# A change to a kernel

A Trainium2 kernel in Tile for eight cores. Each change is traced through the code before it is run; then its result is given, and at the end why.

## The inputs

From the reference program:

~~~python
kernel_name = 'mk_conv_seq_d2_conv_nchw96_r2_7472c2'
~~~

The reference program's inputs, by name, type and shape, before any split over the cores:

~~~text
x: bfloat16 [8, 48, 96, 96]
L0_conv_w_f: bfloat16 [192, 96, 3, 3]
L0_conv_b_f: bfloat16 [192]
L0_conv_w_b: bfloat16 [192, 96, 3, 3]
L0_conv_b_b: bfloat16 [192]
L0_conv_w_proj: bfloat16 [48, 96]
L0_conv_gamma: bfloat16 [48]
L0_conv_beta: bfloat16 [48]
L1_conv_w_pw1: bfloat16 [288, 48]
L1_conv_bn1_g: bfloat16 [288]
L1_conv_bn1_b: bfloat16 [288]
L1_conv_bn1_m: bfloat16 [288]
L1_conv_bn1_v: bfloat16 [288]
L1_conv_w_dw: bfloat16 [288, 1, 3, 3]
L1_conv_bnd_g: bfloat16 [288]
L1_conv_bnd_b: bfloat16 [288]
L1_conv_bnd_m: bfloat16 [288]
L1_conv_bnd_v: bfloat16 [288]
L1_conv_w_pw2: bfloat16 [48, 288]
L1_conv_bn2_g: bfloat16 [48]
L1_conv_bn2_b: bfloat16 [48]
L1_conv_bn2_m: bfloat16 [48]
L1_conv_bn2_v: bfloat16 [48]
L1_conv_w_mask: bfloat16 [1, 48]
L1_conv_b_mask: bfloat16 [1]
L1_conv_w_sal: bfloat16 [288, 48]
L1_conv_b_sal: bfloat16 [288]
~~~

## The kernel

This version passes the check below.

~~~python
import concourse.bass as bass
import concourse.tile as tile
from concourse import mybir
from concourse.libnrt import PhysicalAddress, get_dma_mask_from_physical, logical_to_physical_core_id
BF = mybir.dt.bfloat16
F16 = mybir.dt.float16
F32 = mybir.dt.float32
ACTF = mybir.ActivationFunctionType
ALU = mybir.AluOpType
AX = mybir.AxisListType
N_CORES = 8
C = 48
H = 96
W = 96
WP = W + 2
HID = 288
KC = 3
CK = HID // KC
NPAIR = H // 2
NP1 = NPAIR + 1
NG = 9
GC = 16
BIG = 1.0e30
TOPK = 144
def input_shard_spec():
    return {"x": (("core_a", "core_b", "hbm"), None, None, None)}
def kernel(tc, ins, outs):
    nc = tc.nc
    out = outs[0]
    ins = {k: v[:] for k, v in ins.items()}
    out = out[:]
    x = ins["x"][0]
    from contextlib import ExitStack
    with ExitStack() as es:
        const = es.enter_context(tc.sbuf_pool(name="const", bufs=1))
        big = es.enter_context(tc.sbuf_pool(name="big", bufs=1))
        EL = 24 * 5 * W
        ebuf = [big.tile([128, EL], BF, name=f"ebuf{c}") for c in range(2)]
        ebuf += [big.tile([128, 24 * 4 * W], BF, name="ebuf2"), big.tile([128, 24 * 2 * W], BF, name="ebuf3")]
        xs = ebuf[0][:, 0:H * WP].rearrange("p (a b) -> p a b", b=WP)
        hs = ebuf[1][:, 0:H * WP].bitcast(F16).rearrange("p (a b) -> p a b", b=WP)
        Y = big.tile([128, NP1, W], F32, name="Y")
        X1 = big.tile([128, NP1, WP], F16, name="X1")
        XP = big.tile([128, NP1, W], BF, name="XP")
        Wx = const.tile([128, 3, 4, 128], BF, name="Wx")
        Wh = const.tile([128, 3, 4, 128], BF, name="Wh")
        ident = const.tile([128, 128], BF, name="ident")
        identh = const.tile([128, 128], F16, name="identh")
        ones = const.tile([128, 128], BF, name="ones")
        wraw = []
        for d, nm in enumerate(("L0_conv_w_f", "L0_conv_w_b")):
            t = const.tile([96, 2, 96, 9], BF, name=f"wraw{d}")
            for g in range(2):
                eng = nc.sync if g == 0 else nc.scalar
                eng.dma_start(out=t[:, g], in_=ins[nm][g * 96:(g + 1) * 96].rearrange("o i a b -> o i (a b)"))
            wraw.append(t)
        nc.vector.memset(ones[:], 1.0)
        prime = const.tile([128, 1], F16, name="prime")
        nc.scalar.activation(prime[:], ones[:, 0:1], ACTF.Sigmoid)
        nc.gpsimd.affine_select(out=ident[:], in_=ones[:], pattern=[[-1, 128]],
                                compare_op=ALU.is_equal, fill=0.0, base=0, channel_multiplier=1)
        CH = ((0, 4), (4, 16), (16, 40), (40, 96))
        def xprep(eng, t0, t1):
            for p0 in (32, 96):
                eng.memset(xs[p0:p0 + 32, t0:t1, :], 1.0)
            eng.memset(xs[:, t0:t1, 0:1], 0.0)
            eng.memset(xs[:, t0:t1, WP - 1:WP], 0.0)
        def xload(t0, t1):
            nc.sync.dma_start(out=xs[0:C, t0:t1, 1:W + 1], in_=x[:, t0:t1, :])
            nc.scalar.dma_start(out=xs[64:64 + C, t0:t1, 1:W + 1], in_=x[:, ::-1, :][:, t0:t1, :])
        xprep(nc.vector, *CH[0])
        xload(*CH[0])
        nc.vector.memset(Wx[:], 0.0)
        for d, nm in enumerate(("L0_conv_b_f", "L0_conv_b_b")):
            eng = nc.sync if d == 0 else nc.scalar
            eng.dma_start(out=Wx[48:49, 1, :, d * 64:d * 64 + C],
                          in_=ins[nm].rearrange("(o g c) -> o g c", o=1, g=4))
        nc.gpsimd.memset(Wh[:], 0.0)
        nc.gpsimd.memset(hs[:, :, 0:1], 0.0)
        nc.gpsimd.memset(hs[:, :, WP - 1:WP], 0.0)
        nc.vector.tensor_copy(identh[:], ident[:])
        for ch in CH[1:]:
            xprep(nc.gpsimd, *ch)
            xload(*ch)
        with tc.psum_pool(name="ptr", bufs=2) as ptr:
            wu = ptr.tile([128, 128], F32, name="wu", tag="wu")
            for _ in range(34):
                nc.tensor.matmul(wu[:], lhsT=ones[:], rhs=ones[:], start=True, stop=True)
            for part, dst in ((0, Wx), (1, Wh)):
                pt = ptr.tile([128, 3, 192], BF, name="pt")
                for d in range(2):
                    for k in range(3):
                        for g in range(2):
                            nc.tensor.transpose(
                                pt[d * 64:d * 64 + C, k, g * 96:(g + 1) * 96],
                                wraw[d][:, g, part * C:(part + 1) * C, 3 + k],
                                ident[0:96, 0:96])
                for d in range(2):
                    o = dst[d * 64:d * 64 + C, :, :, d * 64:d * 64 + C]
                    i = pt[d * 64:d * 64 + C].rearrange("p k (g c) -> p k g c", g=4)
                    if d == 0 or part == 1:
                        nc.vector.tensor_copy(o, i)
                    else:
                        nc.scalar.copy(o, i)
        gpool = es.enter_context(tc.sbuf_pool(name="gpool", bufs=2))
        stats = const.tile([128, NPAIR, 6], F32, name="stats")
        PL = const.tile([128, 4, 128], BF, name="PL")
        prm = const.tile([CK, 8, KC], BF, name="prm")
        w1r = const.tile([CK, KC, 48], BF, name="w1r")
        wdr = const.tile([CK, KC, 9], BF, name="wdr")
        wsr = const.tile([CK, KC, 64], BF, name="wsr")
        w2r = const.tile([48, HID], BF, name="w2r")
        w2s = const.tile([48, HID], BF, name="w2s")
        po = const.tile([128, 6], BF, name="po")
        wm = const.tile([128, 1], BF, name="wm")
        w1s = const.tile([CK, KC, 2, 64], BF, name="w1s")
        DR = const.tile([CK, KC, 58], F16, name="DR")
        WS = const.tile([128, HID], F32, name="WS")
        L1C = const.tile([128, NG, 2, GC], BF, name="L1C")
        W2C = const.tile([96, NG, 128], F16, name="W2C")
        LW = const.tile([128, 64], BF, name="LW")
        wm2 = const.tile([128, 2], BF, name="wm2")
        T3 = const.tile([96, 96], BF, name="T3")
        PS = const.tile([128, 2, 64], F32, name="PS")
        identf = const.tile([128, 128], F32, name="identf")
        wp = const.tile([48, 96], BF, name="wp")
        mhalf = const.tile([128, KC], F32, name="mhalf")
        t2c = const.tile([128, 1], F32, name="t2c")
        gneg = const.tile([128, 1], F32, name="gneg")
        epst = const.tile([128, 2], F32, name="epst")
        Lt = const.tile([CK, KC, HID], BF, name="Lt")
        iof = const.tile([CK, NG, 8, GC], BF, name="iof")
        ioi = const.tile([CK, NG * GC], mybir.dt.int32, name="ioi")
        BM = const.tile([128, 3, 3, 2], F16, name="BM")
        DEL = const.tile([128, GC], F16, name="DEL")
        em = const.tile([128, 2, 4], F32, name="em")
        e01 = const.tile([128, 2], F32, name="e01")
        R = big.tile([128, 16, 3, W], F16, name="R")
        mk = big.tile([128, 16, 3, W], BF, name="mk")
        NMt = const.tile([98, WP], F16, name="NMt")
        Mt = const.tile([96, 98], BF, name="Mt")
        Mv = const.tile([96, 2, NP1], BF, name="Mv")
        Ms = const.tile([96, 98], BF, name="Ms")
        def setup_pool():
            g = nc.gpsimd
            g.memset(ebuf[0][:, H * WP:], 0.0)
            g.memset(ebuf[1][:, H * WP:], 0.0)
            g.memset(ebuf[2][:], 0.0)
            g.memset(ebuf[3][:], 0.0)
            for t in (PL, wsr, po, wm, wm2, w1s, LW, L1C, W2C, XP, Mt, Mv):
                g.memset(t[:], 0.0)
            g.dma_start(out=wp[:], in_=ins["L0_conv_w_proj"])
            g.memset(X1[:], 0.0)
            for p0, s0 in ((32, 1), (96, 0)):
                g.memset(XP[p0:p0 + 32, s0:s0 + NPAIR, :], 1.0)
            g.dma_start(out=XP[0:C, 1:NP1, :], in_=x[:, 1::2, :])
            g.dma_start(out=XP[64:64 + C, 0:NPAIR, :], in_=x[:, 0::2, :])
            g.memset(mhalf[:], -0.5)
            g.memset(NMt[:], 1.0)
            g.memset(R[:], 0.0)
            g.memset(Lt[:], 1.0)
            g.memset(BM[:], 1.0)
            g.memset(em[:], 1.0)
            g.dma_start(out=w2r[:], in_=ins["L1_conv_w_pw2"])
            names = ("bn1_g", "bn1_b", "bn1_m", "bn1_v", "bnd_g", "bnd_b", "bnd_m", "bnd_v")
            for j, n in enumerate(names):
                g.dma_start(out=prm[:, j, :], in_=ins["L1_conv_" + n].rearrange("(k p) -> p k", p=CK),
                            allow_slow_non_contiguous=True)
            g.dma_start(out=w1r[:], in_=ins["L1_conv_w_pw1"].rearrange("(k p) c -> p k c", p=CK))
            g.dma_start(out=wsr[:, :, 0:48], in_=ins["L1_conv_w_sal"].rearrange("(k p) c -> p k c", p=CK))
            g.dma_start(out=wsr[:, :, 48:49], in_=ins["L1_conv_b_sal"].rearrange("(k p o) -> p k o", p=CK, o=1),
                        allow_slow_non_contiguous=True)
            g.dma_start(out=wdr[:], in_=ins["L1_conv_w_dw"].rearrange("(k p) o a b -> p k (o a b)", p=CK))
            for hf in range(2):
                b0 = hf * 64
                for j, n in enumerate(("L0_conv_gamma", "L0_conv_beta", "L1_conv_bn2_g", "L1_conv_bn2_b",
                                       "L1_conv_bn2_m", "L1_conv_bn2_v")):
                    g.dma_start(out=po[b0:b0 + 48, j:j + 1], in_=ins[n].rearrange("(p o) -> p o", o=1),
                                allow_slow_non_contiguous=True)
                g.dma_start(out=wm[b0:b0 + 48, :], in_=ins["L1_conv_w_mask"].rearrange("o p -> p o"),
                            allow_slow_non_contiguous=True)
                g.dma_start(out=wm[b0 + 48:b0 + 49, :], in_=ins["L1_conv_b_mask"].rearrange("(p o) -> p o", o=1))
            def fold(name, gg, b, m, v, shape):
                p, n = shape
                sd = const.tile(shape, F32, name=name + "sd")
                s = const.tile(shape, F32, name=name + "s")
                t = const.tile(shape, F32, name=name + "t")
                g.tensor_scalar(sd[:], v, 1e-5, None, op0=ALU.add)
                g.tensor_tensor(sd[:], sd[:], mhalf[0:p, 0:n], op=ALU.pow)
                g.tensor_tensor(s[:], gg, sd[:], op=ALU.mult)
                g.tensor_tensor(t[:], m, s[:], op=ALU.mult)
                g.tensor_tensor(t[:], b, t[:], op=ALU.subtract)
                return s, t
            s1, t1 = fold("f1", prm[:, 0], prm[:, 1], prm[:, 2], prm[:, 3], [CK, KC])
            sdw, tdw = fold("fd", prm[:, 4], prm[:, 5], prm[:, 6], prm[:, 7], [CK, KC])
            s2, t2 = fold("f2", po[:, 2:3], po[:, 3:4], po[:, 4:5], po[:, 5:6], [128, 1])
            for h in range(2):
                for k in range(KC):
                    g.tensor_scalar(w1s[:, k, h, 0:48], w1r[:, k, :], s1[:, k:k + 1], None, op0=ALU.mult)
                g.tensor_copy(w1s[:, :, h, 48:49], t1[:].rearrange("p (k o) -> p k o", o=1))
                g.memset(w1s[:, :, h, 49:50], -BIG)
            g.tensor_scalar(w2s[:], w2r[:], s2[0:48, :], None, op0=ALU.mult)
            g.tensor_copy(t2c[:], t2[:])
            g.memset(epst[:, 0:1], 0.0)
            g.memset(epst[:, 1:2], 1e-5)
            g.tensor_scalar(gneg[:], po[:, 0:1], -1.0, None, op0=ALU.mult)
            for k in range(KC):
                g.tensor_scalar(DR[:, k, 0:9], wdr[:, k, :], sdw[:, k:k + 1], None, op0=ALU.mult)
            g.tensor_copy(DR[:, :, 9:10], tdw[:].rearrange("p (k o) -> p k o", o=1))
            for hf in range(2):
                b0 = hf * 64
                g.tensor_copy(LW[b0:b0 + 64, :], wm[b0:b0 + 64, :].broadcast_to([64, 64]))
                g.tensor_copy(wm2[b0:b0 + 64, hf:hf + 1], wm[b0:b0 + 64, :])
            g.tensor_copy(identf[:], ident[:])
            for hf in range(2):
                b0 = hf * 64
                for j in range(2):
                    g.tensor_scalar(PS[b0:b0 + 64, j, :], identf[b0:b0 + 64, b0:b0 + 64], 1.0 / 16, None, op0=ALU.mult)
            for sg_, b in ((1, 1), (-1, 1)):
                src = ones[0:96, 0:96] if sg_ == 1 else T3[:]
                g.affine_select(out=T3[:], in_=src, pattern=[[sg_, 96]], compare_op=ALU.is_ge, fill=0.0, base=b,
                                channel_multiplier=-sg_)
            for k in range(KC):
                g.affine_select(out=Lt[:, k, :], in_=Lt[:, k, :], pattern=[[-1, HID]], compare_op=ALU.is_ge, fill=0.0,
                                base=CK * k - 1, channel_multiplier=1)
            g.iota(ioi[:], pattern=[[1, NG * GC]], base=0, channel_multiplier=0)
            g.tensor_copy(iof[:], ioi[:].rearrange("p (g o c) -> p g o c", o=1, c=GC).broadcast_to([CK, NG, 8, GC]))
            g.affine_select(out=BM[:], in_=BM[:], pattern=[[-16, 3], [-16, 3], [-48, 2]], compare_op=ALU.is_ge, fill=0.0, base=0,
                            channel_multiplier=1)
            g.affine_select(out=BM[:], in_=BM[:], pattern=[[16, 3], [16, 3], [48, 2]], compare_op=ALU.is_ge, fill=0.0, base=15,
                            channel_multiplier=-1)
            g.affine_select(out=em[:], in_=em[:], pattern=[[-16, 2], [-32, 4]], compare_op=ALU.is_ge, fill=0.0, base=0,
                            channel_multiplier=1)
            g.affine_select(out=em[:], in_=em[:], pattern=[[16, 2], [32, 4]], compare_op=ALU.is_ge, fill=0.0, base=15,
                            channel_multiplier=-1)
            g.tensor_tensor(e01[:], em[:, :, 0], em[:, :, 1], op=ALU.add)
            g.tensor_tensor(e01[:], e01[:], em[:, :, 2], op=ALU.add)
            g.tensor_tensor(e01[:], e01[:], em[:, :, 3], op=ALU.add)
            g.tensor_tensor(DEL[:], ident[:, 0:GC], ident[:, GC:2 * GC], op=ALU.add)
            for r in range(2, 8):
                g.tensor_tensor(DEL[:], DEL[:], ident[:, r * GC:(r + 1) * GC], op=ALU.add)
        setup_pool()
        xps = const.tile([128, 2], F32, name="xps")
        with tc.psum_pool(name="pg", bufs=1) as pg, tc.psum_pool(name="pc", bufs=2) as pcp, \
                tc.psum_pool(name="py", bufs=2) as pyp, \
                tc.manual_schedule(engines={mybir.EngineType.PE, mybir.EngineType.Activation, mybir.EngineType.DVE}):
            def bg_proj():
                pt = pyp.tile([128, 2, 48], BF, name="ptl", tag="y")
                nc.tensor.transpose(pt[0:48, 0, :], wp[:, 0:48], ident[0:48, 0:48])
                nc.tensor.transpose(pt[64:112, 0, :], wp[:, 48:96], ident[0:48, 0:48])
                for j in range(2):
                    nc.vector.tensor_copy(PL[0:48, 2 * j, 64 * j:64 * j + 48], pt[0:48, 0, :])
                    nc.vector.tensor_copy(PL[64:112, 2 * j + 1, 64 * j:64 * j + 48], pt[64:112, 0, :])
            def bg_ws(hf):
                b0 = hf * 64
                def f():
                    pt = pyp.tile([128, HID], BF, name="ptr", tag="y")
                    for k in range(KC):
                        nc.tensor.transpose(pt[b0:b0 + 64, k * CK:(k + 1) * CK], wsr[:, k, :], ident[0:CK, 0:CK])
                    nc.vector.tensor_copy(WS[b0:b0 + 64, :], pt[b0:b0 + 64, :])
                return f
            def bg_w2():
                pt = pyp.tile([CK, KC, 48], BF, name="ptw", tag="y")
                for k in range(KC):
                    nc.tensor.transpose(pt[:, k, :], w2s[:, k * CK:(k + 1) * CK], ident[0:48, 0:48])
                nc.vector.tensor_copy(DR[:, :, 10:58], pt[:])
            def bg_xs(j):
                def f():
                    o = gpool.tile([128, NP1 * W // 16], BF, name="xjunk")
                    nc.vector.tensor_scalar(o[:], XP[:].rearrange("p a b -> p (a b)")[:, j * 294:(j + 1) * 294], 1.0, 0.0,
                                            op0=ALU.mult, op1=ALU.add, accum_out=xacc[:, j:j + 1])
                return f
            xacc = const.tile([128, 16], F32, name="xacc")
            bg = {24: bg_proj, 42: bg_ws(0), 43: bg_ws(1), 44: bg_w2}
            for j in range(16):
                bg[25 + j] = bg_xs(j)
            GI, GF, GG, GO = 0, 1, 2, 3
            psg = [pg.tile([128, W], F32, name=f"ps{g}") for g in range(4)]
            def xpart(t, g):
                for k in range(3):
                    nc.tensor.matmul(psg[g][:], lhsT=Wx[:, k, g, :], rhs=xs[:, t, k:k + W],
                                     start=(k == 0), stop=(t == 0 and k == 2))
            def hpart(t, g):
                if t > 0:
                    for k in range(3):
                        nc.tensor.matmul(psg[g][:], lhsT=Wh[:, k, g, :], rhs=hs[:, t - 1, k:k + W],
                                         start=False, stop=(k == 2))
            def slot(p):
                if p == 0:
                    return 64, 128, 0
                if p == NPAIR:
                    return 0, 64, 0
                return 0, 128, p
            def yproj_mm(p):
                mm = []
                if p > 0:
                    mm += [(0, 2 * p - 1), (1, H - 2 * p)]
                if p < NPAIR:
                    mm += [(2, 2 * p), (3, H - 1 - 2 * p)]
                yp = pyp.tile([128, W], F32, name="yp", tag="y")
                for i, (w, r) in enumerate(mm):
                    nc.tensor.matmul(yp[:], lhsT=PL[:, w, :], rhs=hs[:, r, 1:W + 1], start=(i == 0), stop=(i == len(mm) - 1))
                return yp
            def yproj_ev(p, yp):
                lo, hi, s = slot(p)
                nc.scalar.copy(Y[:, p, :], yp[:])
                nc.vector.bn_stats(stats[lo:hi, s, :], yp[lo:hi])
            ysched = {49: [24], 95: [47, 1]}
            for t in range(50, 94, 2):
                ysched[t + 1] = [t // 2]
                ysched[t + 2] = [NPAIR - t // 2]
            for g in (GF, GI, GG, GO):
                xpart(0, g)
            cprev = None
            for t in range(H):
                acts = {}
                for g in (GF, GI, GG, GO):
                    hpart(t, g)
                    a_ = gpool.tile([128, W], F16, name=f"a{g}")
                    nc.scalar.activation(a_[:], psg[g][:], ACTF.Tanh if g == GG else ACTF.Sigmoid)
                    acts[g] = a_
                v = gpool.tile([128, W], F16, name="v")
                u = gpool.tile([128, W], F16, name="u")
                if t > 0:
                    nc.vector.tensor_tensor(v[:], acts[GF][:], cprev[:], op=ALU.mult)
                nc.vector.tensor_tensor(u[:], acts[GI][:], acts[GG][:], op=ALU.mult)
                cn = pcp.tile([128, W], F32, name="cn")
                if t + 1 < H:
                    for g in (GF, GI):
                        xpart(t + 1, g)
                if t > 0:
                    nc.tensor.matmul(cn[:], lhsT=identh[:], rhs=v[:], start=True, stop=False)
                nc.tensor.matmul(cn[:], lhsT=identh[:], rhs=u[:], start=(t == 0), stop=True)
                if t + 1 < H:
                    for g in (GG, GO):
                        xpart(t + 1, g)
                yps = [(p, yproj_mm(p)) for p in ysched.get(t, [])]
                if t < 12:
                    for _ in range(2):
                        wu = pyp.tile([128, W], F32, name="wu2", tag="y")
                        nc.tensor.matmul(wu[:], lhsT=ones[:], rhs=ones[:, 0:W], start=True, stop=True)
                th = gpool.tile([128, W], F16, name="th")
                nc.scalar.activation(th[:], cn[:], ACTF.Tanh)
                nc.vector.tensor_tensor(hs[:, t, 1:W + 1], acts[GO][:], th[:], op=ALU.mult)
                for p, yp in yps:
                    yproj_ev(p, yp)
                cprev = cn
                if t in bg:
                    bg[t]()
            for p in (NPAIR, 0):
                yproj_ev(p, yproj_mm(p))
            nc.vector.tensor_reduce(xps[:, 0:1], xacc[:], axis=AX.X, op=ALU.add)
        NBL = (5, 5, 4, 2)
        BS = (0, 5, 10, 14)
        NCHK = len(NBL)
        MB = max(NBL)
        def x1row(row):
            return (0, (row + 1) // 2) if row % 2 else (1, row // 2)
        mv = const.tile([128, 2], F32, name="mv")
        nc.vector.bn_aggr(mv[:], stats[:].rearrange("p a b -> p (a b)"))
        mine = const.tile([128, 2], F32, name="mine")
        every = const.tile([128, 8, 2], F32, name="every")
        nc.vector.tensor_copy(mine[:, 0:1], mv[:, 0:1])
        nc.vector.scalar_tensor_tensor(mine[:, 1:2], mv[:, 0:1], mv[:, 0:1], mv[:, 1:2], op0=ALU.mult, op1=ALU.add)
        with tc.collective(replica_groups=[list(range(8))], shared_outs=[every[:]], sems=1) as cc:
            (recv,) = cc.sems
            cc.remote_dma_broadcast_einops(every[:], mine[:], remote_sem=recv, repeat="R p f -> S p R f")
            cc.wait_inc(recv, 16, acquire=[every[:]])
        tot = const.tile([128, 2], F32, name="tot")
        nc.vector.tensor_reduce(tot[:], every[:].rearrange("p r f -> p f r"), axis=AX.X, op=ALU.add)
        ms = const.tile([128, 2], F32, name="ms")
        var = const.tile([128, 1], F32, name="var")
        m2 = const.tile([128, 1], F32, name="m2")
        av = const.tile([128, 1], F32, name="av")
        bv = const.tile([128, 1], F32, name="bv")
        r16 = big.tile([128, NP1, W], F16, name="r16")
        psx = const.tile([128, 5], F32, name="psx")
        prep = const.tile([128, 128], F32, name="prep")
        pool_s = const.tile([128, 1], F32, name="pool_s")
        sg = const.tile([128, HID], F32, name="sg")
        scol = const.tile([CK, KC], F32, name="scol")
        junk = const.tile([CK, 6, HID], BF, name="junk")
        rk = const.tile([CK, 2, KC], F32, name="rk")
        rank = const.tile([CK, KC], F32, name="rank")
        Sel = const.tile([CK, KC, NG, 8, GC], F16, name="Sel")
        W9 = const.tile([128, NG, 10], F16, name="W9")
        tdb = const.tile([128, NG], F32, name="tdb")
        Wt = const.tile([128, 3, NG, 3, 6], F16, name="Wt")
        D = const.tile([128, NG, 3, 6, GC], F16, name="D")
        def dwband(g):
            nc.vector.tensor_tensor(
                D[:, g].rearrange("p d r c -> p (d r) c"),
                Wt[:, 0, g].rearrange("p d (r o) -> p (d r) o", o=1).broadcast_to([128, 18, GC]),
                DEL[:].rearrange("p (o c) -> p o c", o=1).broadcast_to([128, 18, GC]), op=ALU.mult)
        pz = es.enter_context(tc.psum_pool(name="pz", bufs=1))
        hp = es.enter_context(tc.sbuf_pool(name="hp", bufs=4))
        mp = es.enter_context(tc.sbuf_pool(name="mp", bufs=2))
        evs = [ebuf[c][:, 0:8 * 3 * NBL[c] * W].rearrange("p (r f) -> p r f", r=N_CORES) for c in range(NCHK)]
        ET = mybir.EngineType
        with tc.manual_schedule(engines={ET.PE, ET.Activation, ET.DVE}):
            pst = pz.tile([128, 2], F32, name="pst", tag="b0")
            nc.tensor.matmul(pst[:], lhsT=PS[:].rearrange("p a b -> p (a b)"), rhs=tot[:], start=True, stop=True)
            nc.vector.tensor_tensor(ms[:], pst[:], epst[:], op=ALU.add)
            nc.vector.scalar_tensor_tensor(var[:], ms[:, 0:1], ms[:, 0:1], ms[:, 1:2], op0=ALU.mult, op1=ALU.subtract)
            nc.vector.tensor_scalar(var[:], var[:], -1.0, 1e-5, op0=ALU.mult, op1=ALU.max)
            nc.gpsimd.tensor_tensor(var[:], var[:], mhalf[:, 0:1], op=ALU.pow)
            nc.vector.tensor_tensor(m2[:], gneg[:], var[:], op=ALU.mult)
            nc.vector.tensor_tensor(av[:], po[:, 0:1], var[:], op=ALU.mult)
            nc.vector.scalar_tensor_tensor(bv[:], ms[:, 0:1], m2[:], po[:, 1:2], op0=ALU.mult, op1=ALU.add)
            ml = pz.tile([96, NP1, 2], F32, name="ml", tag="b1")
            CHX = ((0, 1), (48, 49), (1, 17), (17, 33), (33, 48))
            def mlmm(l, h):
                for p in range(l, h):
                    nc.tensor.matmul(ml[:, p, :], lhsT=X1[:, p, 1:W + 1], rhs=wm2[:], start=True, stop=True)
            def x1add(l, h):
                nc.vector.tensor_tensor(X1[:, l:h, 1:W + 1], r16[:, l:h, :], XP[:, l:h, :], op=ALU.add)
            for c, (l, h) in enumerate(CHX):
                nc.scalar.activation(r16[:, l:h, :], Y[:, l:h, :], ACTF.Relu, bias=bv[:], scale=av[:],
                                     accum_out=psx[:, c:c + 1])
                if c == len(CHX) - 1:
                    break
                x1add(l, h)
                if c == 1:
                    nc.vector.memset(psx[0:64, 0:1], 0.0)
                    nc.vector.memset(psx[64:128, 1:2], 0.0)
                mlmm(l, h)
            nc.vector.tensor_reduce(pool_s[:], psx[:], axis=AX.X, op=ALU.add)
            nc.vector.tensor_tensor(pool_s[:], pool_s[:], xps[:, 0:1], op=ALU.add)
            nc.vector.tensor_scalar(prep[:], pool_s[:].broadcast_to([128, 128]), 1.0 / (H * W), None, op0=ALU.mult)
            zp = pz.tile([128, HID], F32, name="zp", tag="b5")
            nc.tensor.matmul(zp[:], lhsT=prep[:], rhs=WS[:], start=True, stop=True)
            nc.scalar.activation(sg[:], zp[:], ACTF.Sigmoid)
            x1add(*CHX[-1])
            mlmm(*CHX[-1])
            sc = pz.tile([CK, KC, 128], F32, name="sc", tag="b2")
            for k in range(KC):
                nc.tensor.transpose(sc[:, k, :], sg[:, k * CK:(k + 1) * CK], identf[:])
            nc.vector.tensor_scalar(Mt[:, 1:97], ml[:].rearrange("p a b -> p (a b)")[:, 1:97], 0.0, None, op0=ALU.is_ge)
            nc.vector.tensor_tensor(Ms[:, 1:97], Mt[:, 0:96], Mt[:, 1:97], op=ALU.add)
            nc.vector.tensor_tensor(Mv[:, 0, 1:NP1], Ms[:, 2:97:2], Mt[:, 3:98:2], op=ALU.add)
            nc.vector.tensor_tensor(Mv[:, 1, 0:NPAIR], Ms[:, 1:96:2], Mt[:, 2:97:2], op=ALU.add)
            nm = pz.tile([98, W], F32, name="nm", tag="b0")
            nc.tensor.matmul(nm[:], lhsT=Mv[:].rearrange("w h p -> w (h p)"), rhs=T3[:], start=True, stop=True)
            nc.vector.tensor_copy(scol[:], sc[:, :, 0])
            for k in range(KC):
                nc.vector.tensor_scalar(junk[:, k], sg[0:CK, :], scol[:, k:k + 1], 0.0, op0=ALU.is_gt, op1=ALU.add,
                                        accum_out=rk[:, 0, k:k + 1])
                if k == 0:
                    nc.vector.tensor_scalar(NMt[:, 1:W + 1], nm[:], 0.5, None, op0=ALU.is_lt)
                    nc.sync.dma_start(out=X1[49:50, :, :], in_=NMt[0:49, :])
                    nc.sync.dma_start(out=X1[113:114, :, :], in_=NMt[49:98, :])
                nc.vector.scalar_tensor_tensor(junk[:, 3 + k], sg[0:CK, :], scol[:, k:k + 1], Lt[:, k, :], op0=ALU.is_equal,
                                               op1=ALU.mult, accum_out=rk[:, 1, k:k + 1])
            nc.vector.tensor_tensor(rank[:], rk[:, 0], rk[:, 1], op=ALU.add)
            for k in range(KC):
                nc.vector.tensor_scalar(Sel[:, k], iof[:], rank[:, k:k + 1], None, op0=ALU.is_equal)
            for hf in range(2):
                for m in range(3):
                    sh, sl = x1row(3 * hf + m)
                    nc.sync.dma_start(out=R[64 * hf:64 * hf + C, :, m, :], in_=X1[64 * sh:64 * sh + C, sl:sl + 46:3, 1:W + 1])
            for i in range(3 * NCHK):
                c, m = divmod(i, 3)
                b0, n = BS[c], NBL[c]
                lg = pz.tile([128, 5, W], F32, name="lg", tag=("b3", "b4")[i % 2])
                for hf in range(2):
                    sh, sl = x1row(6 * b0 + 3 * hf + m)
                    nc.tensor.matmul(lg[64 * hf:64 * hf + 64, 0:n], lhsT=LW[64 * sh:64 * sh + 49, :],
                                     rhs=X1[64 * sh:64 * sh + 49, sl:sl + 3 * n - 2:3, 1:W + 1], start=True, stop=True,
                                     tile_position=(64 * sh, 64 * hf))
                nc.scalar.copy(mk[:, b0:b0 + n, m, :], lg[:, 0:n])
            g1 = pz.tile([128, NG, GC], F32, name="g1", tag="b5")
            gA = pz.tile([128, 5, 58], F32, name="gA", tag="b6")
            gB = pz.tile([128, 4, 58], F32, name="gB", tag="b7")
            for k in range(KC):
                nc.tensor.matmul(g1[:], lhsT=w1s[:, k].rearrange("p a b -> p (a b)"),
                                 rhs=Sel[:, k, :, 0, :], start=(k == 0), stop=(k == KC - 1))
            for g in range(NG):
                o = gA[:, g, :] if g < 5 else gB[:, g - 5, :]
                for k in range(KC):
                    lt = Sel[:, k, g].rearrange("p r c -> p (r c)")
                    nc.tensor.matmul(o, lhsT=lt, rhs=DR[:, k, :], start=(k == 0), stop=(k == KC - 1))
            for h in range(2):
                nc.scalar.copy(L1C[64 * h:64 * h + 64, :, h, :], g1[64 * h:64 * h + 64])
            for gt, l, h in ((gA, 0, 5), (gB, 5, 9)):
                nc.vector.tensor_copy(W9[:, l:h, :], gt[:, :, 0:10])
                nc.scalar.copy(tdb[:, l:h], gt[:, :, 9])
                nc.scalar.activation(W2C[:, l:h, 64:112], gt[0:96, :, 10:58], ACTF.Copy, scale=e01[0:96, 1:2])
                nc.scalar.activation(W2C[:, l:h, 0:48], gt[0:96, :, 10:58], ACTF.Copy, scale=e01[0:96, 0:1])
                n = h - l
                for dy in range(3):
                    nc.vector.tensor_tensor(
                        Wt[:, dy, l:h],
                        W9[:, l:h, dy * 3:dy * 3 + 3].rearrange("p g (d o) -> p g d o", o=1).broadcast_to([128, n, 3, 6]),
                        BM[:, dy].rearrange("p m e -> p (m e)").rearrange("p (a b r) -> p a b r", a=1, b=1)
                        .broadcast_to([128, n, 3, 6]), op=ALU.mult)
                nc.vector.tensor_tensor(Wt[:, 0, l:h], Wt[:, 0, l:h], Wt[:, 1, l:h], op=ALU.add)
                nc.vector.tensor_tensor(Wt[:, 0, l:h], Wt[:, 0, l:h], Wt[:, 2, l:h], op=ALU.add)
                if l == 0:
                    for g in range(2):
                        dwband(g)
        def pw1(i):
            c, g = divmod(i, NG)
            n = NBL[c]
            p = pz.tile([128, MB, WP], F32, name="p1", tag=("b0", "b1")[i % 2])
            for m in range(4):
                l = 3 * BS[c] + m
                nc.tensor.matmul(p[32 * m:32 * m + 32, 0:n], lhsT=L1C[:, g].rearrange("p a b -> p (a b)"),
                                 rhs=X1[:, l:l + 3 * (n - 1) + 1:3, :], start=True, stop=True, tile_position=(0, 32 * m))
            hh = hp.tile([128, MB, WP], BF, name="hh")
            nc.vector.tensor_scalar(hh[:, 0:n], p[:, 0:n], 0.0, None, op0=ALU.max)
            return hh
        def dw(i, hh):
            c, g = divmod(i, NG)
            n = NBL[c]
            p = pz.tile([96, MB, W], F32, name="pd", tag=("b2", "b3")[i % 2])
            for dx in range(3):
                nc.tensor.matmul(p[:, 0:n], lhsT=D[:, g, dx].rearrange("p r c -> p (r c)"), rhs=hh[:, 0:n, dx:dx + W],
                                 start=(dx == 0), stop=(dx == 2))
            gt = hp.tile([96, MB, W], BF, name="gt")
            nc.scalar.activation(gt[:, 0:n], p[:, 0:n], ACTF.Relu, bias=tdb[0:96, g:g + 1])
            return gt
        pos = {}
        def pw2(i, gt):
            c, g = divmod(i, NG)
            n = NBL[c]
            if g == 0:
                pos[c] = [pz.tile([128, MB, W], F32, name=f"po{m}", tag=("b4", "b5", "b6")[m]) for m in range(3)]
            for m in range(3):
                nc.tensor.matmul(pos[c][m][:, 0:n], lhsT=W2C[32 * m:32 * m + 32, g, :], rhs=gt[32 * m:32 * m + 32, 0:n],
                                 start=(g == 0), stop=(g == NG - 1), tile_position=(32 * m, 0))
            if g == 4:
                mc = mk[:, BS[c]:BS[c] + n]
                nc.vector.tensor_scalar(mc, mc, 0.0, None, op0=ALU.is_ge)
            if g == NG - 1:
                z = mp.tile([128, MB, 3, W], F16, name="z")
                for m in range(3):
                    nc.scalar.activation(z[:, 0:n, m, :], pos[c][m][:, 0:n], ACTF.Identity, bias=t2c[:])
                ob = mp.tile([128, MB, 3, W], BF, name="ob")
                nc.vector.tensor_tensor(z[:, 0:n], z[:, 0:n], mk[:, BS[c]:BS[c] + n], op=ALU.mult)
                nc.vector.tensor_tensor(ob[:, 0:n], z[:, 0:n], R[:, BS[c]:BS[c] + n], op=ALU.add)
                return c, ob[0:112, 0:n].rearrange("p a b w -> p (a b w)")
            return None
        def send(c, ob):
            ev = evs[c]
            rv = cc.sems[c]
            for arm in tc.SwitchCoreId([mybir.EngineType.Pool], n=256):
                rank = arm.logical % N_CORES
                base = arm.logical - rank
                phys = [logical_to_physical_core_id(base + r, arm.node_id_4, trn_type="TRN2") for r in range(N_CORES)]
                masks = [get_dma_mask_from_physical(p, phys[0]) for p in phys]
                pa = PhysicalAddress.from_phys(phys[0])
                cc.remote_dma(ev[0:112, rank, :], ob, remote_sem=rv, pid=pa.pnc, routing_id=pa.rid,
                              dma_engine_mask=masks[rank])
                if rank == 0:
                    cc.wait_inc(rv, sum(bin(m).count("1") for m in masks), acquire=[ev])
            r0, r1 = 6 * BS[c], 6 * (BS[c] + NBL[c])
            for hf in range(2):
                for b in range(N_CORES):
                    nc.sync.dma_start(
                        out=out[b][:, r0:r1, :].rearrange("c (n h m) w -> c h n (m w)", h=2, m=3)[:, hf],
                        in_=ev[64 * hf:64 * hf + 48, b, :].rearrange("p (n f) -> p n f", f=3 * W))
        with tc.collective(replica_groups=[list(range(N_CORES))], shared_outs=evs, sems=NCHK) as cc:
            N = NCHK * NG
            P = 2
            todo = list(range(0, N + 2 * P, P))
            st = {}
            while todo:
                sent = None
                with tc.manual_schedule(engines={ET.PE, ET.Activation, ET.DVE}):
                    while todo and sent is None:
                        j = todo.pop(0)
                        if j < N:
                            hh = [pw1(i) for i in range(j, j + P)]
                            for g in range(j + P, min(j + 2 * P, NG)):
                                dwband(g)
                        if j >= P and j - P < N:
                            st_g = [dw(i, h) for i, h in zip(range(j - P, j), st["hh"])]
                        if j >= 2 * P:
                            for i, gt in zip(range(j - 2 * P, j - P), st["g"]):
                                sent = pw2(i, gt) or sent
                        if j < N:
                            st["hh"] = hh
                        if j >= P and j - P < N:
                            st["g"] = st_g
                send(*sent)
~~~

## The check

Each version is built for the chip and then run in the instruction-level simulator with its race detector on. The run must end, and the outputs must be finite and agree with the reference within bounds. A version can fail by a data race, a semaphore race, a deadlock, NaN or inf, wrong values, a read of memory that it has not written, or a refusal by the build. The simulator fills memory that was never written with NaN and refuses most reads of bytes that still belong to an earlier tile. Tile gives a tile its slot at its first write; tiles of one tag take their slots in the order in which the code first writes them, while other ready work may be reordered; a deadlock over slots is found when the kernel is built.

## Change 1, to the kernel above

~~~diff
--- before.py
+++ after.py
@@ -36,20 +36,22 @@
         big = es.enter_context(tc.sbuf_pool(name="big", bufs=1))
         EL = 24 * 5 * W
         ebuf = [big.tile([128, EL], BF, name=f"ebuf{c}") for c in range(2)]
-        ebuf += [big.tile([128, 24 * 4 * W], BF, name="ebuf2"), big.tile([128, 24 * 2 * W], BF, name="ebuf3")]
+        ebuf += [big.tile([128, max(24 * n * W, n // 2 * NP1 * W)], BF, name=f"ebuft{n}") for n in (3, 2, 1)]
         xs = ebuf[0][:, 0:H * WP].rearrange("p (a b) -> p a b", b=WP)
         hs = ebuf[1][:, 0:H * WP].bitcast(F16).rearrange("p (a b) -> p a b", b=WP)
         Y = big.tile([128, NP1, W], F32, name="Y")
         X1 = big.tile([128, NP1, WP], F16, name="X1")
-        XP = big.tile([128, NP1, W], BF, name="XP")
+        XP = ebuf[3][:, 0:NP1 * W].rearrange("p (a b) -> p a b", b=W)
         Wx = const.tile([128, 3, 4, 128], BF, name="Wx")
         Wh = const.tile([128, 3, 4, 128], BF, name="Wh")
         ident = const.tile([128, 128], BF, name="ident")
         identh = const.tile([128, 128], F16, name="identh")
         ones = const.tile([128, 128], BF, name="ones")
         wraw = []
+        wrs = ExitStack()
+        wrp = wrs.enter_context(tc.sbuf_pool(name="wrp", bufs=1))
         for d, nm in enumerate(("L0_conv_w_f", "L0_conv_w_b")):
-            t = const.tile([96, 2, 96, 9], BF, name=f"wraw{d}")
+            t = wrp.tile([96, 2, 96, 9], BF, name=f"wraw{d}")
             for g in range(2):
                 eng = nc.sync if g == 0 else nc.scalar
                 eng.dma_start(out=t[:, g], in_=ins[nm][g * 96:(g + 1) * 96].rearrange("o i a b -> o i (a b)"))
@@ -102,6 +104,7 @@
                         nc.vector.tensor_copy(o, i)
                     else:
                         nc.scalar.copy(o, i)
+        wrs.close()
         gpool = es.enter_context(tc.sbuf_pool(name="gpool", bufs=2))
         stats = const.tile([128, NPAIR, 6], F32, name="stats")
         PL = const.tile([128, 4, 128], BF, name="PL")
@@ -127,6 +130,7 @@
         mhalf = const.tile([128, KC], F32, name="mhalf")
         t2c = const.tile([128, 1], F32, name="t2c")
         gneg = const.tile([128, 1], F32, name="gneg")
+        onef = const.tile([CK, 1], F32, name="onef")
         epst = const.tile([128, 2], F32, name="epst")
         Lt = const.tile([CK, KC, HID], BF, name="Lt")
         iof = const.tile([CK, NG, 8, GC], BF, name="iof")
@@ -145,8 +149,8 @@
             g = nc.gpsimd
             g.memset(ebuf[0][:, H * WP:], 0.0)
             g.memset(ebuf[1][:, H * WP:], 0.0)
-            g.memset(ebuf[2][:], 0.0)
-            g.memset(ebuf[3][:], 0.0)
+            for e in ebuf[2:]:
+                g.memset(e[:], 0.0)
             for t in (PL, wsr, po, wm, wm2, w1s, LW, L1C, W2C, XP, Mt, Mv):
                 g.memset(t[:], 0.0)
             g.dma_start(out=wp[:], in_=ins["L0_conv_w_proj"])
@@ -202,6 +206,7 @@
             g.tensor_scalar(w2s[:], w2r[:], s2[0:48, :], None, op0=ALU.mult)
             g.tensor_copy(t2c[:], t2[:])
             g.memset(epst[:, 0:1], 0.0)
+            g.memset(onef[:], 1.0)
             g.memset(epst[:, 1:2], 1e-5)
             g.tensor_scalar(gneg[:], po[:, 0:1], -1.0, None, op0=ALU.mult)
             for k in range(KC):
@@ -350,8 +355,8 @@
             for p in (NPAIR, 0):
                 yproj_ev(p, yproj_mm(p))
             nc.vector.tensor_reduce(xps[:, 0:1], xacc[:], axis=AX.X, op=ALU.add)
-        NBL = (5, 5, 4, 2)
-        BS = (0, 5, 10, 14)
+        NBL = (5, 5, 3, 2, 1)
+        BS = (0, 5, 10, 13, 15)
         NCHK = len(NBL)
         MB = max(NBL)
         def x1row(row):
@@ -373,7 +378,7 @@
         m2 = const.tile([128, 1], F32, name="m2")
         av = const.tile([128, 1], F32, name="av")
         bv = const.tile([128, 1], F32, name="bv")
-        r16 = big.tile([128, NP1, W], F16, name="r16")
+        r16 = ebuf[2][:, 0:NP1 * W].bitcast(F16).rearrange("p (a b) -> p a b", b=W)
         psx = const.tile([128, 5], F32, name="psx")
         prep = const.tile([128, 128], F32, name="prep")
         pool_s = const.tile([128, 1], F32, name="pool_s")
@@ -387,11 +392,57 @@
         tdb = const.tile([128, NG], F32, name="tdb")
         Wt = const.tile([128, 3, NG, 3, 6], F16, name="Wt")
         D = const.tile([128, NG, 3, 6, GC], F16, name="D")
-        def dwband(g):
+        tdb2 = const.tile([128, NG], F32, name="tdb2")
+        vsel = const.tile([CK, KC], F32, name="vsel")
+        vsum = const.tile([CK, 1], F32, name="vsum")
+        nsel = const.tile([1, 1], mybir.dt.int32, name="nsel")
+        Yv = Y[:].rearrange("p a b -> p (a b)").bitcast(F16)
+        class MainSet:
+            pass
+        class TieSet:
+            pass
+        MS, TS = MainSet, TieSet
+        MS.Sel, MS.L1C, MS.W2C, MS.W9, MS.tdb, MS.Wt, MS.D = Sel[:], L1C[:], W2C[:], W9[:], tdb[:], Wt[:], D[:]
+        TS.L1C = Yv[:, 0:288].bitcast(BF).rearrange("p (g h c) -> p g h c", g=NG, h=2)
+        TS.W2C = Yv[0:96, 288:1440].rearrange("p (g c) -> p g c", g=NG)
+        TS.W9 = Yv[:, 1440:1530].rearrange("p (g c) -> p g c", g=NG)
+        TS.Wt = Yv[:, 1530:2016].rearrange("p (a g b c) -> p a g b c", a=3, g=NG, b=3)
+        TS.D = Yv[:, 2016:4608].rearrange("p (g d r c) -> p g d r c", g=NG, d=3, r=6)
+        TS.Sel = Yv[0:CK, 4608:8064].rearrange("p (k g r c) -> p k g r c", k=KC, g=NG, r=8)
+        TS.tdb = tdb2[:]
+        def dwband(S, g):
             nc.vector.tensor_tensor(
-                D[:, g].rearrange("p d r c -> p (d r) c"),
-                Wt[:, 0, g].rearrange("p d (r o) -> p (d r) o", o=1).broadcast_to([128, 18, GC]),
+                S.D[:, g].rearrange("p d r c -> p (d r) c"),
+                S.Wt[:, 0, g].rearrange("p d (r o) -> p (d r) o", o=1).broadcast_to([128, 18, GC]),
                 DEL[:].rearrange("p (o c) -> p o c", o=1).broadcast_to([128, 18, GC]), op=ALU.mult)
+        def weights_mm(S):
+            S.g1 = pz.tile([128, NG, GC], F32, name="g1", tag="b5")
+            S.gA = pz.tile([128, 5, 58], F32, name="gA", tag="b6")
+            S.gB = pz.tile([128, 4, 58], F32, name="gB", tag="b7")
+            for k in range(KC):
+                nc.tensor.matmul(S.g1[:], lhsT=w1s[:, k].rearrange("p a b -> p (a b)"),
+                                 rhs=S.Sel[:, k, :, 0, :], start=(k == 0), stop=(k == KC - 1))
+            for h in range(2):
+                nc.scalar.copy(S.L1C[64 * h:64 * h + 64, :, h, :], S.g1[64 * h:64 * h + 64])
+            for g in range(NG):
+                o = S.gA[:, g, :] if g < 5 else S.gB[:, g - 5, :]
+                for k in range(KC):
+                    lt = S.Sel[:, k, g].rearrange("p r c -> p (r c)")
+                    nc.tensor.matmul(o, lhsT=lt, rhs=DR[:, k, :], start=(k == 0), stop=(k == KC - 1))
+        def weights_ev(S, l, h):
+            gt, n = (S.gA, S.gB)[l > 0], h - l
+            nc.vector.tensor_copy(S.W9[:, l:h, :], gt[:, :, 0:10])
+            nc.scalar.copy(S.tdb[:, l:h], gt[:, :, 9])
+            nc.scalar.activation(S.W2C[:, l:h, 64:112], gt[0:96, :, 10:58], ACTF.Copy, scale=e01[0:96, 1:2])
+            nc.scalar.activation(S.W2C[:, l:h, 0:48], gt[0:96, :, 10:58], ACTF.Copy, scale=e01[0:96, 0:1])
+            for dy in range(3):
+                nc.vector.tensor_tensor(
+                    S.Wt[:, dy, l:h],
+                    S.W9[:, l:h, dy * 3:dy * 3 + 3].rearrange("p g (d o) -> p g d o", o=1).broadcast_to([128, n, 3, 6]),
+                    BM[:, dy].rearrange("p m e -> p (m e)").rearrange("p (a b r) -> p a b r", a=1, b=1)
+                    .broadcast_to([128, n, 3, 6]), op=ALU.mult)
+            nc.vector.tensor_tensor(S.Wt[:, 0, l:h], S.Wt[:, 0, l:h], S.Wt[:, 1, l:h], op=ALU.add)
+            nc.vector.tensor_tensor(S.Wt[:, 0, l:h], S.Wt[:, 0, l:h], S.Wt[:, 2, l:h], op=ALU.add)
         pz = es.enter_context(tc.psum_pool(name="pz", bufs=1))
         hp = es.enter_context(tc.sbuf_pool(name="hp", bufs=4))
         mp = es.enter_context(tc.sbuf_pool(name="mp", bufs=2))
@@ -454,6 +505,11 @@
             nc.vector.tensor_tensor(rank[:], rk[:, 0], rk[:, 1], op=ALU.add)
             for k in range(KC):
                 nc.vector.tensor_scalar(Sel[:, k], iof[:], rank[:, k:k + 1], None, op0=ALU.is_equal)
+            nc.vector.tensor_scalar(vsel[:], rk[:, 0], TOPK - 0.5, 0.0, op0=ALU.is_lt, op1=ALU.add, accum_out=vsum[:])
+            nc.vector.tensor_scalar(rank[:], rank[:], -float(TOPK), None, op0=ALU.add)
+            ns = pz.tile([1, 1], F32, name="ns", tag="b1")
+            nc.tensor.matmul(ns[:], lhsT=vsum[:], rhs=onef[:], start=True, stop=True)
+            nc.vector.tensor_copy(nsel[:], ns[:])
             for hf in range(2):
                 for m in range(3):
                     sh, sl = x1row(3 * hf + m)
@@ -468,71 +524,50 @@
                                      rhs=X1[64 * sh:64 * sh + 49, sl:sl + 3 * n - 2:3, 1:W + 1], start=True, stop=True,
                                      tile_position=(64 * sh, 64 * hf))
                 nc.scalar.copy(mk[:, b0:b0 + n, m, :], lg[:, 0:n])
-            g1 = pz.tile([128, NG, GC], F32, name="g1", tag="b5")
-            gA = pz.tile([128, 5, 58], F32, name="gA", tag="b6")
-            gB = pz.tile([128, 4, 58], F32, name="gB", tag="b7")
-            for k in range(KC):
-                nc.tensor.matmul(g1[:], lhsT=w1s[:, k].rearrange("p a b -> p (a b)"),
-                                 rhs=Sel[:, k, :, 0, :], start=(k == 0), stop=(k == KC - 1))
-            for g in range(NG):
-                o = gA[:, g, :] if g < 5 else gB[:, g - 5, :]
-                for k in range(KC):
-                    lt = Sel[:, k, g].rearrange("p r c -> p (r c)")
-                    nc.tensor.matmul(o, lhsT=lt, rhs=DR[:, k, :], start=(k == 0), stop=(k == KC - 1))
-            for h in range(2):
-                nc.scalar.copy(L1C[64 * h:64 * h + 64, :, h, :], g1[64 * h:64 * h + 64])
-            for gt, l, h in ((gA, 0, 5), (gB, 5, 9)):
-                nc.vector.tensor_copy(W9[:, l:h, :], gt[:, :, 0:10])
-                nc.scalar.copy(tdb[:, l:h], gt[:, :, 9])
-                nc.scalar.activation(W2C[:, l:h, 64:112], gt[0:96, :, 10:58], ACTF.Copy, scale=e01[0:96, 1:2])
-                nc.scalar.activation(W2C[:, l:h, 0:48], gt[0:96, :, 10:58], ACTF.Copy, scale=e01[0:96, 0:1])
-                n = h - l
-                for dy in range(3):
-                    nc.vector.tensor_tensor(
-                        Wt[:, dy, l:h],
-                        W9[:, l:h, dy * 3:dy * 3 + 3].rearrange("p g (d o) -> p g d o", o=1).broadcast_to([128, n, 3, 6]),
-                        BM[:, dy].rearrange("p m e -> p (m e)").rearrange("p (a b r) -> p a b r", a=1, b=1)
-                        .broadcast_to([128, n, 3, 6]), op=ALU.mult)
-                nc.vector.tensor_tensor(Wt[:, 0, l:h], Wt[:, 0, l:h], Wt[:, 1, l:h], op=ALU.add)
-                nc.vector.tensor_tensor(Wt[:, 0, l:h], Wt[:, 0, l:h], Wt[:, 2, l:h], op=ALU.add)
-                if l == 0:
-                    for g in range(2):
-                        dwband(g)
-        def pw1(i):
+            weights_mm(MS)
+        def pw1(S, i):
             c, g = divmod(i, NG)
             n = NBL[c]
             p = pz.tile([128, MB, WP], F32, name="p1", tag=("b0", "b1")[i % 2])
             for m in range(4):
                 l = 3 * BS[c] + m
-                nc.tensor.matmul(p[32 * m:32 * m + 32, 0:n], lhsT=L1C[:, g].rearrange("p a b -> p (a b)"),
+                nc.tensor.matmul(p[32 * m:32 * m + 32, 0:n], lhsT=S.L1C[:, g].rearrange("p a b -> p (a b)"),
                                  rhs=X1[:, l:l + 3 * (n - 1) + 1:3, :], start=True, stop=True, tile_position=(0, 32 * m))
-            hh = hp.tile([128, MB, WP], BF, name="hh")
+            hh = hp.tile([128, MB, WP], BF, name="hh", tag="hh" if S is MS else "hht")
             nc.vector.tensor_scalar(hh[:, 0:n], p[:, 0:n], 0.0, None, op0=ALU.max)
             return hh
-        def dw(i, hh):
+        def dw(S, i, hh):
             c, g = divmod(i, NG)
             n = NBL[c]
             p = pz.tile([96, MB, W], F32, name="pd", tag=("b2", "b3")[i % 2])
             for dx in range(3):
-                nc.tensor.matmul(p[:, 0:n], lhsT=D[:, g, dx].rearrange("p r c -> p (r c)"), rhs=hh[:, 0:n, dx:dx + W],
+                nc.tensor.matmul(p[:, 0:n], lhsT=S.D[:, g, dx].rearrange("p r c -> p (r c)"), rhs=hh[:, 0:n, dx:dx + W],
                                  start=(dx == 0), stop=(dx == 2))
-            gt = hp.tile([96, MB, W], BF, name="gt")
-            nc.scalar.activation(gt[:, 0:n], p[:, 0:n], ACTF.Relu, bias=tdb[0:96, g:g + 1])
+            gt = hp.tile([96, MB, W], BF, name="gt", bufs=4)
+            nc.scalar.activation(gt[:, 0:n], p[:, 0:n], ACTF.Relu, bias=S.tdb[0:96, g:g + 1])
             return gt
         pos = {}
-        def pw2(i, gt):
+        def pw2(S, i, gt):
             c, g = divmod(i, NG)
             n = NBL[c]
             if g == 0:
                 pos[c] = [pz.tile([128, MB, W], F32, name=f"po{m}", tag=("b4", "b5", "b6")[m]) for m in range(3)]
             for m in range(3):
-                nc.tensor.matmul(pos[c][m][:, 0:n], lhsT=W2C[32 * m:32 * m + 32, g, :], rhs=gt[32 * m:32 * m + 32, 0:n],
+                nc.tensor.matmul(pos[c][m][:, 0:n], lhsT=S.W2C[32 * m:32 * m + 32, g, :], rhs=gt[32 * m:32 * m + 32, 0:n],
                                  start=(g == 0), stop=(g == NG - 1), tile_position=(32 * m, 0))
-            if g == 4:
+            if g == 4 and S is MS:
                 mc = mk[:, BS[c]:BS[c] + n]
                 nc.vector.tensor_scalar(mc, mc, 0.0, None, op0=ALU.is_ge)
             if g == NG - 1:
                 z = mp.tile([128, MB, 3, W], F16, name="z")
+                if S is TS:
+                    for m in range(3):
+                        nc.scalar.copy(z[:, 0:n, m, :], pos[c][m][:, 0:n])
+                    nc.vector.scalar_tensor_tensor(z[:, 0:n], mk[:, BS[c]:BS[c] + n], 0.0, z[:, 0:n], op0=ALU.is_ge,
+                                                   op1=ALU.mult)
+                    Rc = R[:, BS[c]:BS[c] + n]
+                    nc.vector.tensor_tensor(Rc, Rc, z[:, 0:n], op=ALU.add)
+                    return None
                 for m in range(3):
                     nc.scalar.activation(z[:, 0:n, m, :], pos[c][m][:, 0:n], ACTF.Identity, bias=t2c[:])
                 ob = mp.tile([128, MB, 3, W], BF, name="ob")
@@ -553,33 +588,53 @@
                               dma_engine_mask=masks[rank])
                 if rank == 0:
                     cc.wait_inc(rv, sum(bin(m).count("1") for m in masks), acquire=[ev])
-            r0, r1 = 6 * BS[c], 6 * (BS[c] + NBL[c])
-            for hf in range(2):
-                for b in range(N_CORES):
+            for n in range(NBL[c]):
+                for hf in range(2):
+                    r = 6 * (BS[c] + n) + 3 * hf
                     nc.sync.dma_start(
-                        out=out[b][:, r0:r1, :].rearrange("c (n h m) w -> c h n (m w)", h=2, m=3)[:, hf],
-                        in_=ev[64 * hf:64 * hf + 48, b, :].rearrange("p (n f) -> p n f", f=3 * W))
+                        out=out[:, :, r:r + 3, :].rearrange("b c m w -> c b (m w)"),
+                        in_=ev[64 * hf:64 * hf + 48, :, 3 * W * n:3 * W * (n + 1)])
+        N = NCHK * NG
+        P = 2
+        def step(S, j, st):
+            sent = None
+            nxt = range(j, min(j + P, N)) if j < N else ()
+            hh = [pw1(S, i) for i in nxt]
+            for g in range(j + P, min(j + 2 * P, NG)):
+                dwband(S, g)
+            gts = [dw(S, i, h) for i, h in st.get("hh", ())]
+            for i, gt in st.get("g", ()):
+                sent = pw2(S, i, gt) or sent
+            st["g"] = [(i, gt) for (i, _), gt in zip(st.get("hh", ()), gts)]
+            st["hh"] = list(zip(nxt, hh))
+            return sent
+        def start(S):
+            st = {}
+            weights_ev(S, 0, 5)
+            for g in range(2):
+                dwband(S, g)
+            weights_ev(S, 5, NG)
+            step(S, 0, st)
+            return st
+        with tc.manual_schedule(engines={ET.PE, ET.Activation, ET.DVE}):
+            st = start(MS)
+        nreg = nc.values_load(nsel[0:1, 0:1], min_val=0, max_val=HID)
+        with tc.If(nreg > TOPK):
+            with tc.manual_schedule(engines={ET.PE, ET.Activation, ET.DVE}):
+                nc.vector.memset(TS.L1C, 0.0)
+                nc.vector.memset(TS.W2C, 0.0)
+                for k in range(KC):
+                    nc.vector.tensor_scalar(TS.Sel[:, k], iof[:], rank[:, k:k + 1], vsel[:, k:k + 1], op0=ALU.is_equal,
+                                            op1=ALU.mult)
+                weights_mm(TS)
+                ts = start(TS)
+                for j in range(P, N + 2 * P, P):
+                    step(TS, j, ts)
         with tc.collective(replica_groups=[list(range(N_CORES))], shared_outs=evs, sems=NCHK) as cc:
-            N = NCHK * NG
-            P = 2
-            todo = list(range(0, N + 2 * P, P))
-            st = {}
+            todo = list(range(P, N + 2 * P, P))
             while todo:
                 sent = None
                 with tc.manual_schedule(engines={ET.PE, ET.Activation, ET.DVE}):
                     while todo and sent is None:
-                        j = todo.pop(0)
-                        if j < N:
-                            hh = [pw1(i) for i in range(j, j + P)]
-                            for g in range(j + P, min(j + 2 * P, NG)):
-                                dwband(g)
-                        if j >= P and j - P < N:
-                            st_g = [dw(i, h) for i, h in zip(range(j - P, j), st["hh"])]
-                        if j >= 2 * P:
-                            for i, gt in zip(range(j - 2 * P, j - P), st["g"]):
-                                sent = pw2(i, gt) or sent
-                        if j < N:
-                            st["hh"] = hh
-                        if j >= P and j - P < N:
-                            st["g"] = st_g
+                        sent = step(MS, todo.pop(0), st)
                 send(*sent)
~~~

### Trace

1. Hunks in order.
 - `ebuf` tail becomes three tiles for n = 3, 2, 1. `XP` becomes a view of `ebuf[3]`.
 - `wraw` moves to pool `wrp`, closed before `gpool` opens.
 - New `onef`, with a memset in `setup_pool`. The memsets loop over `ebuf[2:]`.
 - `NBL` becomes (5, 5, 3, 2, 1) and `BS` (0, 5, 10, 13, 15). `r16` becomes a view of `ebuf[2]`.
 - New `tdb2`, `vsel`, `vsum`, `nsel`. Views of `Y` form `TS`; the weight code becomes `weights_mm` and `weights_ev`.
 - `vsel`, the shifted `rank`, and `ns` (tag b1) are computed after `Sel`.
 - `pw1`, `dw`, `pw2` take a set; new tag `hht`; a tie branch adds into `R`.
 - `send` writes out per block. The loop becomes `step`/`start`, with `values_load` and `tc.If` before the collective.

2. Sizes of the receive buffers. n=3: max(6912, 1·49·96=4704) = 6912. n=2: max(4608, 4704) = 4704. n=1: max(2304, 0) = 2304. `evs[c]` needs 24·NBL[c]·96: 11520, 11520, 6912, 4608, 2304. All fit. `XP` takes 4704 of `ebuf[3]`, exactly its length; `r16` takes 4704 of 6912 in `ebuf[2]`. No out-of-bounds index.

3. Can a peer write into `XP` or `r16` while they are in use? `evs[3]` and `evs[2]` lie over them. Their last readers are `x1add(*CHX[-1])`, before the logits. The remote writes belong to `with tc.collective(..., shared_outs=evs, sems=NCHK)`, which is opened after that code and names these views as shared outputs, as it does `ebuf[0]` and `ebuf[1]`, which held `xs` and `hs`. The ready signal of a core therefore follows its own accesses to those tiles. The earlier collective shares only `every`. Local order: `e[:]` memset, `XP` memset, ones, then the DMAs, all tracked on one tile; `r16` is written by ScalarE after the memset of `ebuf[2]`. Closed.

4. Does closing `wrp` early free bytes still in use? The last readers of `wraw` are the transposes `wraw[d][:, g, part * C:(part + 1) * C, 3 + k]`, traced before `wrs.close()`. The release depends on all accessors, and `gpool` tiles are written afterwards. Nesting is last-in first-out: the pool opened in between, `ptr`, has already closed. Closed by the line `wrs.close()` standing after the `ptr` block.

5. SBUF space. Removed per partition: 18432 + 9216 + 9408 (`XP`) + 9408 (`r16`), besides `wraw`'s 6912 becoming reusable. Added: 13824 + 9408 + 4608, `hht` 4·980 = 3920, and a few small columns. The sum falls.

6. Views of `Y`: 4704 fp32 = 9408 fp16. Offsets: L1C 9·2·16 = 288; W2C 9·128 = 1152 to 1440; W9 90 to 1530; Wt 3·9·3·6 = 486 to 2016; D 9·3·6·16 = 2592 to 4608; Sel 3·9·8·16 = 3456 to 8064. No overlap, and 8064 is below 9408. `Y` was last read by the Relu into `r16`, before the If. L1C and W2C are memset to zero before their partial copies; W9, Wt, D and Sel are written in full before use. `tdb2` is written by `nc.scalar.copy(S.tdb[:, l:h], ...)` over 0:5 and 5:9.

7. The tie test. `rk[:, 0]` counts strictly greater values. `vsel` is 1 where that is at most 143, thus for every value not below the 144th. `accum_out=vsum[:]` sums three columns in fp32. `ns` is fp32 [96,1] by [96,1] to [1,1], a matmul form of the kind already used by `prep`/`WS`. `onef` is written by `g.memset(onef[:], 1.0)`. DVE evacuates `ns` to int32 `nsel`, and counts up to 288 are exact. `rank` is lowered by 144 after main `Sel` has read it, so tied extras have indices 0 to 143. At most 288−144 = 144 extras exist, which `iof` covers. The local `rank` inside `send` is a different scope.

8. PSUM tags, one slot each. b1: `ml`, `ns`, then `p1` of i=1; `ml` is read into `Mt` before `ns`, and `ns` is copied out at once. b5: `zp`, `g1`, later `po1`; `g1` is emptied by the L1C copies. b6 and b7: `gA`, `gB`, read in `weights_ev`; `po2` comes later. b2 and b3: `sc` and `lg`, read before `pd`. With 15 `lg` tiles the last index 14 lands in b3 and is copied to `mk`. Could in-order engines form a cycle? ScalarE's L1C copies now precede the `gA` matmuls in trace order and wait only for g1's matmuls. `weights_ev` follows on DVE and ScalarE, then `pw1`. No consumer sits in front of its producer on its queue.

9. State carried over the If. `start(MS)` leaves two `hh` tiles live under tag `hh`, while the tie pass uses `"hht"`. Had they shared a tag of four, two would be pinned; they do not. `gt` has no live MS tile at this point, because `step(S, 0, st)` has empty `hh` and `g`. `pos` is overwritten for each chunk at g=0 and MS has started none. The b0/b1 tiles of MS are emptied into `hh` before the If.

10. Loop by hand, N=45. j=0: `pw1` 0 and 1, dwband 2 and 3. j=2: `pw1` 2 and 3, dwband 4 and 5, `dw` 0 and 1. j=4: dwband 6 and 7, `dw` 2 and 3, `pw2` 0 and 1. j=6: dwband 8. A `D[g]` always precedes its `dw`. j=12: `pw2` 8 and 9; 8 ends chunk 0, 9 opens chunk 1, and `or sent` keeps the result. j=44: `min(j + P, N)` gives only 44. j=46: `dw` 44, `pw2` 42 and 43. j=48: `pw2` 44, sending chunk 4. Chunk ends 8, 17, 26, 35, 44 lie in five different steps, so none is lost, and the last `todo` entry delivers a non-None `sent` to `send(*sent)`.

11. Indices for n=1. In `pw1`, l = 45+m to 48, slice `l:l+1:3`, inside 49. In `lg`, row 95 gives (0, 48), slice 48:49. Blocks 0–15 are each covered once.

12. The tie branch in `pw2`. `scalar_tensor_tensor` has `mk` and `z` in SBUF, both from partition 0. `mk` is still raw, because thresholding at g=4 is limited to `S is MS`, which runs after the If. `Rc` then gains the masked contribution without a second `t2c`. W2C is zero in columns 48–63 and 112–127, so `z` is finite on all partitions. Unselected columns have L1C zero, tdb zero and W2C zero, so they add 0 even beside `-BIG`.

13. Output DMA. `ob` is laid out (n, m, w), 288 per n. `ev[64*hf:64*hf+48, :, 288n:288(n+1)]` is [48, 8, 288]; the DRAM view `c b (m w)` is [48, 8, 288] with rows r to r+3 contiguous, and r = 6(BS+n)+3hf equals the old `(n h m)` order. It follows `acquire=[ev]`.

14. `values_load`, `tc.If` with a register condition, and `bufs=4` on a tile are builder interfaces whose bodies are left out. `tc.If(rv < n)` is a documented form. The collective lies outside the If, so cores taking different branches still all reach it. Whether manual schedules nest inside an If is not shown.

15. No failing access was met. The riskiest is the reuse of `ebuf[2]`/`ebuf[3]` for `r16`/`XP` under remote writes, closed by `shared_outs=evs` after their last reads. The residual risk is the builder's handling of the If. A pass is expected.

Verdict before the run: it passes the check (chance of passing: 77 in 100).

### Result

The version passed the check.

## Why change 1 passed

A near version deadlocked:

~~~text
concourse.bass_interp.DeadlockException: Deadlock detected!
Tile hh_5256 (needed by I-5188, BassTileConditionalBlock from kernel.py::622) is waiting for a slot of tag 'hh' (without tag= or offset=, a tile's tag is its name) of pool 'hp' (bufs=6); only 2 of that tag's slots are held (by hh_5162, hh_5169), but this control-flow block can't start until as many are free as its body uses.
If the tiles on a line above must be live at the same time, raise bufs= for their tag or give some of them another tag.
Core 0, ins I-6029, InstMatmult from kernel.py::534 deadlocked waiting for instruction I-5978, InstMatmult from kernel.py::534 to start in instruction I-6029
[cut]
~~~

From that version to this one:

~~~diff
--- before.py
+++ after.py
@@ -445,5 +445,5 @@
             nc.vector.tensor_tensor(S.Wt[:, 0, l:h], S.Wt[:, 0, l:h], S.Wt[:, 2, l:h], op=ALU.add)
         pz = es.enter_context(tc.psum_pool(name="pz", bufs=1))
-        hp = es.enter_context(tc.sbuf_pool(name="hp", bufs=6))
+        hp = es.enter_context(tc.sbuf_pool(name="hp", bufs=4))
         mp = es.enter_context(tc.sbuf_pool(name="mp", bufs=2))
         evs = [ebuf[c][:, 0:8 * 3 * NBL[c] * W].rearrange("p (r f) -> p r f", r=N_CORES) for c in range(NCHK)]
@@ -534,5 +534,5 @@
                 nc.tensor.matmul(p[32 * m:32 * m + 32, 0:n], lhsT=S.L1C[:, g].rearrange("p a b -> p (a b)"),
                                  rhs=X1[:, l:l + 3 * (n - 1) + 1:3, :], start=True, stop=True, tile_position=(0, 32 * m))
-            hh = hp.tile([128, MB, WP], BF, name="hh")
+            hh = hp.tile([128, MB, WP], BF, name="hh", tag="hh" if S is MS else "hht")
             nc.vector.tensor_scalar(hh[:, 0:n], p[:, 0:n], 0.0, None, op0=ALU.max)
             return hh
@@ -589,10 +589,10 @@
                 if rank == 0:
                     cc.wait_inc(rv, sum(bin(m).count("1") for m in masks), acquire=[ev])
-            r0, r1 = 6 * BS[c], 6 * (BS[c] + NBL[c])
-            for hf in range(2):
-                eng = nc.scalar if (c == NCHK - 1 and hf) else nc.sync
-                eng.dma_start(
-                    out=out[:, :, r0:r1, :].rearrange("b c (n h m) w -> c h b n (m w)", h=2, m=3)[:, hf],
-                    in_=ev[64 * hf:64 * hf + 48].rearrange("p b (n f) -> p b n f", f=3 * W))
+            for n in range(NBL[c]):
+                for hf in range(2):
+                    r = 6 * (BS[c] + n) + 3 * hf
+                    nc.sync.dma_start(
+                        out=out[:, :, r:r + 3, :].rearrange("b c m w -> c b (m w)"),
+                        in_=ev[64 * hf:64 * hf + 48, :, 3 * W * n:3 * W * (n + 1)])
         N = NCHK * NG
         P = 2
~~~

The place most likely to break is the pair of `hh` tiles that `st = start(MS)` leaves live across `with tc.If(nreg > TOPK):`. Their only readers are the `dw` calls of the main loop, which come after the If and write `pd` tiles of tags b2 and b3, tags that the tie pass writes first inside the If, so here their slots cannot be freed before the block ends. Inside the If the tie pass calls `pw1` too.

The near version let both passes use tag `hh` in a pool with bufs=6. Its message states the rule: the "control-flow block can't start until as many are free as its body uses". Two slots were held, by hh_5162 and hh_5169, so at most four of six were free. The block waited for more, while the holders are released only by `dw` work behind the block. That the body asks for more than four is inferred from the message; its count is not printed.

Here `tag="hh" if S is MS else "hht"` gives the tie pass slots of its own. At entry no `hht` tile is held, so all four are free, and the two live `hh` tiles no longer count. `gt` keeps one tag, but `start(MS)` makes no `gt` tile: `st` is empty when `step(S, 0, st)` runs. The smaller bufs alone would have left fewer `hh` slots free, and the output DMA hunk touches no tile of `hp`.

On a chip. No chip run of this version is shown, and a pass in the simulator leaves that open.

The trace in hindsight. The forecast was right, and step 9 decided it: two live `hh` tiles, a separate `hht`, no live `gt`. Its reason is thinner than the rule: with six slots and two held, four remained and the block still could not start, because it asks for its slots before it begins.

The byte counts of step 5 hold on a recount. `XP` is 49·96 bf16, 4704 elements of 2 bytes, so 9408; `r16` likewise 9408; `ebuf2` is 9216 elements, 18432 bytes, and `ebuf3` 4608 elements, 9216 bytes. Each `wraw` tile is 2·96·9 bf16, 3456 bytes, and two give 6912. 

Step 14 rested on left-out builder code; the pass settles that doubt for the build and simulator.

To carry over. When a Tile If is inserted between the writer and reader of a tile, check each tag its body shares with tiles live across it: the block needs its slots free before it starts.
